# A change to a kernel

A Trainium2 kernel in raw Bass. Each change is traced through the code before it is run; then its result is given, and at the end why.

## The inputs

The reference program's inputs, by name, type and shape:

~~~text
L0_attn_x: float32 [16, 256, 128]
L0_attn_Wqkv: float32 [128, 3072]
L0_attn_Wout: float32 [1024, 128]
L0_attn_bout: float32 [128]
L0_ffn_ln1_w: float32 [128]
L0_ffn_ln2_w: float32 [128]
L0_ffn_wqkv: float32 [192, 128]
L0_ffn_wo: float32 [128, 128]
L0_ffn_gate_w: float32 [8, 128]
L0_ffn_w13: float32 [8, 512, 128]
L0_ffn_w2: float32 [8, 128, 256]
L1_attn_Wq: float32 [128, 1024]
L1_attn_Wk: float32 [128, 1024]
L1_attn_Wv: float32 [128, 1024]
L1_attn_Wg: float32 [128, 1024]
L1_attn_bg: float32 [1024]
L1_attn_Wo: float32 [1024, 128]
L1_attn_ln1_w: float32 [128]
L1_attn_ln1_b: float32 [128]
L1_attn_ln2_w: float32 [128]
L1_attn_ln2_b: float32 [128]
L1_attn_W1: float32 [128, 512]
L1_attn_b1: float32 [512]
L1_attn_W2: float32 [512, 128]
L1_attn_b2: float32 [128]
L1_ffn_Wg: float32 [128, 8]
L1_ffn_bg: float32 [8]
L1_ffn_W1: float32 [8, 128, 512]
L1_ffn_b1: float32 [8, 512]
L1_ffn_W2: float32 [8, 512, 128]
L1_ffn_b2: float32 [8, 128]
~~~

## The kernel

This version passes the check below. Parts that the changes do not touch are left out, as marked.

~~~python
from contextlib import ExitStack
import concourse.bass as bass
import numpy as np
from concourse import mybir
B, N, D = 16, 256, 128
P = 128
NT = N // P
H, DH = 16, 64
NP = H // 2
INNER = H * DH
NHF, NKV, HD = 16, 4, 8
GR = NHF // NKV
E = 8
F0 = 256
F1 = 512
CH = 64
# ... lines 17 to 22 left out
TPE = CAP // P
# ... lines 24 to 33 left out
def uses_in_order(stages):
# ... lines 35 to 43 left out
    def first_z():
        if "P" in stages:
            names.append("zT")
        if "C" in stages:
            names.append("rank1")
        if "P" in stages:
            names.extend(["z00", "z01", "z10", "z11"])
# ... lines 51 to 59 stand in the diff
        names += [f"rq{j}" for j in range(2)] + [f"rs{j}" for j in range(2)] + ["rk", "v9"]
        names += [f"k{t}{c}" for t in range(NT) for c in range(2)]
        over("hT")
        names += [f"sc{n}" for n in range(4)]
        over("gate")
        names += [f"v{t}{c}" for t in range(NT) for c in range(2)]
        tile_step(0)
# ... lines 67 to 86 stand in the diff
        names += ["wo"]
        tile_step(7)
    elif "C" in stages:
# ... lines 90 to 109 left out
        names += ["f0", "f1"]
        tile_step(5)
        names += ["w2"]
# ... lines 113 to 120 stand in the diff
                over("rank")
        if "H" in stages:
            names.append("xT")
# ... lines 124 to 129 left out
    for stages, times in SEGMENTS:
# ... lines 131 to 142 left out
TILE_STEPS = (("tile", "loaded"), ("tile", "out"), ("tile", "stored"))
# ... lines 144 to 150 stand in the diff
    "P": {"act_chain": 4, "dve_chain": 13, "ez_clamped": 2, "acc0_ready": 1, "inA_free": 1, "inA_ready": 1, "kT_ready": 1, "ln1_rstd": 1, "ln1_stat": 1,
# ... lines 152 to 162 left out
def build(nc, A, out, debug=None):
    dt = mybir.dt
    f32, b16 = dt.float32, dt.bfloat16
    ALU, ACT, AX = mybir.AluOpType, mybir.ActivationFunctionType, mybir.AxisListType
    ctx = ExitStack()
    with ctx:
        def sb(name, shape, d=f32):
            return ctx.enter_context(nc.sbuf_tensor(name, shape, d))
        wa = sb("wa", [P, 6400])
        wqkv0 = wa[:, 0:3072]
        wrope = wa[:, 3072:4352].rearrange("p (a n) -> p a n", a=10)
        wout0 = wa[:, 4352:5376].rearrange("p (a n) -> p a n", a=NP)
        woR = wa[:, 5376:5888].rearrange("p (a n) -> p a n", a=GR)
        ropec = wa[:, 5888:6400].rearrange("p (a n) -> p a n", a=2)
        lqkvg = wa[:, 0:4096]
        lwo = wa[:, 4096:5120].rearrange("p (a n) -> p a n", a=NP)
        lw1 = wa[:, 5120:5632]
        lw2 = wa[:, 5632:6144].rearrange("p (a n) -> p a n", a=4)
# ... lines 181 to 187 stand in the diff
        b2b = sb("b2b", [P, D])
        tri = sb("tri", [P, P])
        strict = sb("strict", [P, P])
        tri64 = sb("tri64", [P, CH])
        ident = sb("ident", [P, P])
# ... lines 193 to 199 stand in the diff
        xn = sb("xn", [P, NT, D])
# ... lines 201 to 204 left out
        hT = sb("hT_s", [P, N])
# ... lines 206 to 213 left out
        big = sb("big", [P, 2 * INNER + NT * H * V0 + 2 * INNER])
        reg = sb("reg", [P, 12 * 512])
# ... lines 216 to 248 left out
        s0 = recA[:, 0:NT * D].rearrange("p (t d) -> p t d", t=NT)
# ... lines 250 to 280 left out
        slotf1 = rt[:, 112:114]
# ... lines 282 to 288 stand in the diff
        e_k = reg[:, 2048:4096].rearrange("p (t f) -> p t f", t=NT)
# ... lines 290 to 300 left out
        el = reg[:, 2048:4096].rearrange("p (a n) -> p a n", a=NP)
# ... lines 302 to 304 left out
        kT = reg[:, 4096:6144].rearrange("p (a n) -> p a n", a=NP)
# ... lines 306 to 309 left out
        XR = [nc.dram_tensor(f"rows{h}", (ROWS, D), f32).ap() for h in range(2)]
        YR = [nc.dram_tensor(f"outs{h}", (ROWS, D), f32).ap() for h in range(2)]
# ... lines 312 to 314 left out
        def sem(name):
            if name not in sems:
                sems[name] = ctx.enter_context(nc.semaphore(name))
            return sems[name]
        for b in range(RING):
            sem(f"bank{b}_full"), sem(f"bank{b}_free")
        now = {}
# ... lines 322 to 333 left out
        def bank(use):
            return psum[:, now["plan"][use][0], :]
        def given(name, n=1, by=1):
            before = sum(times * in_body(stages, name) for stages, times in SEGMENTS[:now["n"]])
            return sem(name), now["i"] * (in_body(now["stages"], name) * by) + (before + n) * by
        def signals(name):
            now["count"][name] = now["count"].get(name, 0) + 1
            return sem(name), 1
# ... lines 342 to 346 left out
        def fills(use):
            return sem(f"bank{now['plan'][use][0]}_full"), 1
        def filled(use):
            return sem(f"bank{now['plan'][use][0]}_full"), bank_uses(use, 0)
        def frees(use):
            return sem(f"bank{now['plan'][use][0]}_free"), 1
        def emptied(use):
            return sem(f"bank{now['plan'][use][0]}_free"), bank_uses(use, 0)
        def read_out(use):
            return sem(f"bank{now['plan'][use][0]}_free"), bank_uses(use, 1)
# ... lines 357 to 359 left out
        def kd_b16(i):
            return reg[0:1, i * 512:(i + 1) * 512].bitcast(b16)
# ... lines 362 to 364 left out
        def _(sp):
# ... lines 366 to 368 left out
            def load(dst, src):
                NLOAD[0] += 1
                sp.dma_start(dst, src).then_inc(sem("weights"), 16)
# ... lines 372 to 389 left out
            load(mg[:, :], A["mg"])
# ... lines 391 to 406 stand in the diff
                sp.dma_start(buffer[E * CAP:].rearrange("(p r) d -> p (r d)", p=P), zero_rows[:, 0:10 * D]).then_inc(sem("later_zeros"), 16)
            for s in range(TB):
                sp.sem_inc(sem(f"tile{s}_stored"), 16)
            sp.sem_inc(sem("recA_stored"), 16)
            sp.sem_inc(sem("recC_stored"), 16)
# ... lines 412 to 456 left out
            def last_tiles():
                rows, outs, places = XR[1].rearrange("(j p) d -> j p d", p=P), YR[1].rearrange("(j p) d -> j p d", p=P), []
                def load(j):
                    s, n = j % TF, j // TF
                    sp.wait_ge(*given(f"tile{s}_out", n + 1))
                    where = sp.value_load(tab[0:1, 3, j:j + 1], min_val=0, max_val=ROWS // P - 1)
                    expert = sp.value_load(tab[0:1, 3, NTB + j:NTB + j + 1], min_val=0, max_val=E - 1)
                    places.append(where)
                    sp.dma_start(wF[s], A["wD"][expert]).then_inc(sem(f"tile{s}_loaded"), 16)
                    sp.dma_start(tx[:, s, :], rows[where]).then_inc(sem(f"tile{s}_loaded"), 16)
# ... lines 467 to 491 left out
            def body():
# ... lines 493 to 498 left out
                if now["n"] == 4:
                    sp.wait_ge(*read_out("v11"))
                    sp.dma_start(lqkvg, A["lqkvg"]).then_inc(sem("weights1"), 16)
                if now["n"] == 5:
                    sp.wait_ge(*given("h2_ready"))
                    for dst, name in ((lwo, "lwo"), (lw1, "lw1"), (lw2, "lw2")):
                        sp.dma_start(dst, A[name]).then_inc(sem("weights2"), 16)
                def record_A():
                    if "G" in stages:
                        sp.wait_ge(*given("slots_ready"))
                        sp.dma_start(KA[row("G")], recA[:, :]).then_inc(sem("recA_stored"), 16)
# ... lines 510 to 517 left out
                    tiles("D", place, record)
# ... lines 519 to 551 left out
        def _(g):
# ... lines 553 to 559 left out
            def scatter():
                rows = XR[half("G")]
# ... lines 562 to 577 left out
                g.dma_start(inA[:, :], KA[row("P")]).then_inc(sem("inA_ready"), 16)
# ... lines 579 to 584 left out
                        nc.gpsimd.indirect_dma_start(yg[:, k, t, :], None, YR[half("P")], bass.IndirectOffsetOnAxis(ap=slots_in[:, c:c + 1], axis=0)).then_inc(sem("yg_ready"), 16)
# ... lines 586 to 643 left out
        def _(pe):
            mm = nc.tensor.matmul
            def tr(dst, src, idn=None):
                k = src.shape[0]
                return nc.tensor.transpose(dst, src, ident[0:k, 0:k])
# ... lines 649 to 687 left out
            def z_inputs():
# ... lines 689 to 691 left out
                pe.wait_ge(*emptied("zT"))
                for t in range(NT):
                    tr(bank("zT")[:, t * P:(t + 1) * P], xn1p[:, t, :])
# ... lines 695 to 709 stand in the diff
                if "H" not in now["stages"]:
# ... lines 711 to 715 left out
                last.then_inc(*fills("xT"))
            def gate():
# ... lines 718 to 723 left out
                last.then_inc(*fills("gate"))
            def h2_turned():
                if "G" not in now["stages"]:
                    return
                pe.wait_ge(*given("h2_ready"))
                pe.wait_ge(*emptied("hT"))
# ... lines 730 to 735 stand in the diff
                    for t in range(NT):
                        for c in range(2):
                            pe.wait_ge(*emptied(f"{name}{t}{c}"))
                            mm(bank(f"{name}{t}{c}"), xnT[:, t * P:(t + 1) * P],
                                    wqkv0[:, off + c * 512:off + (c + 1) * 512], start=True, stop=True).then_inc(*fills(f"{name}{t}{c}"))
# ... lines 741 to 764 left out
                def scores_T(part):
# ... lines 766 to 772 left out
                    for g, use in enumerate(uses):
                        rows = slice(32 * g, 32 * g + HD + GR)
                        mm(bank(use), kr[rows, kt * P:(kt + 1) * P], qr[rows, :, t * P:(t + 1) * P],
                           start=(kt != t), stop=True).then_inc(*fills(use))
                def numerators(t):
# ... lines 778 to 780 left out
                    for hh in range(2):
                        for c in range(2):
                            pe.wait_ge(*emptied(f"num{t}{2 * hh + c}"))
                        pe.sem_inc(sem("tiles_open"), 1)
                        for a in range(4):
                            for ch in range(2):
                                tokens = slice(t * P + ch * CH, t * P + (ch + 1) * CH)
                                for c in range(2):
                                    rows = slice(c * DH, (c + 1) * DH)
                                    last = mm(bank(f"num{t}{2 * hh + c}")[ch * CH:(ch + 1) * CH, a * V0:(a + 1) * V0], qt[rows, 4 * hh + a, tokens],
# ... lines 791 to 803 stand in the diff
                    pe.sem_inc(sem("tiles_open"), 1)
# ... lines 805 to 820 left out
                for j in range(4):
                    pe.wait_ge(*emptied(f"q{j}"))
                    for a in range(2):
                        pr = 2 * j + a
# ... lines 825 to 843 left out
                pe.wait_ge(*given("rope_ready"))
                scores(0)
                gate()
                tokens("v", 2 * INNER)
                tile_step(0)
# ... lines 849 to 854 stand in the diff
                    pe.wait_ge(*emptied(f"kv{hh}"))
                    for a in range(4):
                        for t in range(NT):
                            for c in range(2):
                                hd = 2 * (4 * hh + a) + c
                                last = mm(bank(f"kv{hh}")[c * DH:(c + 1) * DH, a * V0:(a + 1) * V0], k_tok[:, t, hd * DH:(hd + 1) * DH],
                                          v_tok[:, t, hd, :], start=(t == 0), stop=(t == NT - 1))
# ... lines 862 to 870 stand in the diff
                scores_T(1)
                scores_T(2)
# ... lines 873 to 889 stand in the diff
                pe.wait_ge(*emptied("wo"))
# ... lines 891 to 893 left out
                last.then_inc(*fills("wo"))
                tile_step(7)
            def first_qk(name, off):
                if "P" not in now["stages"]:
                    return
                for j in range(4):
                    pe.wait_ge(*emptied(f"{name}{j}"))
                    for a in range(2):
                        pr = 2 * j + a
                        last = mm(bank(f"{name}{j}")[:, a * N:(a + 1) * N], lqkvg[:, off + pr * P:off + (pr + 1) * P], xT[:, 1, :], start=True, stop=True)
                    last.then_inc(*fills(f"{name}{j}"))
            def attention1():
                zT = xT[:, 1, :]
                pe.wait_ge(*given("sq_done", 0))
                for j in range(4):
                    pe.wait_ge(*emptied(f"nq{j}"))
# ... lines 910 to 922 stand in the diff
                    pe.wait_ge(*given("at3_ready", t + 1))
                    for c in range(2):
                        pe.wait_ge(*emptied(f"d{t}{c}"))
                        mm(bank(f"d{t}{c}"), identb[:, :], dmask[:, :, :], start=True, stop=False)
                        mm(bank(f"d{t}{c}"), strict[:, :], at3[:, t, c::2, :], start=False, stop=True).then_inc(*fills(f"d{t}{c}"))
                for t in range(NT):
                    for c in range(2):
                        pe.wait_ge(*emptied(f"te{t}{c}"))
                        mm(bank(f"te{t}{c}"), strict[:, :], a_tok[:, t, c * 512:(c + 1) * 512], start=True, stop=True).then_inc(*fills(f"te{t}{c}"))
                for t in range(NT):
                    for c in range(2):
                        pe.wait_ge(*emptied(f"tv{t}{c}"))
                        mm(bank(f"tv{t}{c}"), zT[:, t * P:(t + 1) * P], lqkvg[:, 2 * INNER + c * 512:2 * INNER + (c + 1) * 512], start=True, stop=True).then_inc(*fills(f"tv{t}{c}"))
                tile_step(2)
                pe.wait_ge(*emptied("gate1"))
# ... lines 938 to 943 stand in the diff
                        pe.wait_ge(*emptied(f"s{t}{c}"))
                    pe.sem_inc(sem("tiles_open"), 1)
                    for pr in range(NP):
                        for ch in range(2):
                            cc = t * P + ch * CH
                            for c in range(2):
                                last = mm(bank(f"s{t}{c}")[ch * CH:(ch + 1) * CH, pr * CH:(pr + 1) * CH],
                                          kT[c * DH:(c + 1) * DH, pr, cc:cc + CH], qt[c * DH:(c + 1) * DH, pr, cc:cc + CH],
# ... lines 952 to 971 stand in the diff
                    for n in chunks:
                        pe.wait_ge(*emptied(f"st{n}"))
                    pe.sem_inc(sem("tiles_open"), 1)
                    for hd in range(H):
                        pr, c = hd // 2, hd % 2
# ... lines 977 to 984 left out
                for hh in range(2):
                    for ch in range(2):
                        pe.wait_ge(*emptied(f"o{ch}{hh}"))
                    pe.sem_inc(sem("tiles_open"), 1)
                    for a in range(4):
                        for t in range(NT):
                            for ch in range(2):
                                rows, cols_out = slice(ch * CH, (ch + 1) * CH), slice((2 * a + t) * CH, (2 * a + t + 1) * CH)
# ... lines 993 to 999 left out
                pe.sem_inc(sem("tiles_open"), 1)
                for flip in range(2):
                    for a in range(4):
                        for n in (2, 1, 3):
                            t, ch = n // 2, n % 2
                            for c in range(2):
                                hh, rows = c ^ flip, slice(c * DH, (c + 1) * DH)
                                last = mm(bank(f"o{ch}{hh}")[rows, (2 * a + t) * CH:(2 * a + t + 1) * CH], st[rows, n - 1, 4 * hh + a, :],
                                          el[rows, 4 * hh + a, n * CH:(n + 1) * CH], start=False, stop=(a == 3 and n >= 2))
                                if flip == 1 and a == 3 and n >= 2:
# ... lines 1010 to 1016 stand in the diff
                    for pr in range(NP):
                        last = mm(bank("wo1")[:, t * P:(t + 1) * P], oT1[:, pr, t * P:(t + 1) * P], lwo[:, pr, :], start=(pr == 0), stop=(pr == NP - 1))
                last.then_inc(*fills("wo1"))
# ... lines 1020 to 1042 left out
            def body():
# ... lines 1044 to 1047 left out
                else:
                    if now["n"] == 5:
# ... lines 1050 to 1069 stand in the diff
                    pe.wait_ge(sem("zeros"), ZEROS)
# ... lines 1071 to 1078 left out
        def _(act):
            af = nc.scalar.activation
# ... lines 1081 to 1094 left out
            def tile_step(u):
# ... lines 1096 to 1099 left out
                if u < count:
                    act.wait_ge(*filled(f"tx{u}"))
                    scale = cols[:, 1:2] if "B" in stages else 1.0
# ... lines 1103 to 1121 left out
            def first_q(j):
# ... lines 1123 to 1125 left out
                src = bank(f"lq{j}").rearrange("p (a n) -> p a n", a=2)
# ... lines 1127 to 1135 left out
                act.sem_inc(*signals("kT_ready"))
# ... lines 1137 to 1141 left out
            def z_products(t):
                if "P" not in now["stages"]:
                    return
                for c in range(2):
                    act.wait_ge(*filled(f"z{t}{c}"))
                    af(a_tok[:, t, c * 512:(c + 1) * 512], bank(f"z{t}{c}"), ACT.Exp, scale=-1.0).then_inc(*frees(f"z{t}{c}"))
# ... lines 1148 to 1157 left out
            def h2_turned():
                if "G" not in now["stages"]:
                    return
                act.wait_ge(*filled("hT"))
                af(hT[:, :], bank("hT")[:, 0:N], ACT.Copy, scale=cols[:, 1:2]).then_inc(*frees("hT"))
            def gap_raised():
                if "G" not in now["stages"]:
# ... lines 1165 to 1170 stand in the diff
                    af(e_q[:, 2 * j:2 * j + 2, :], bank(f"q{j}").rearrange("p (a n) -> p a n", a=2), ACT.Exp).then_inc(*signals("eq"))
                    af(qt[:, 2 * j:2 * j + 2, :], bank(f"q{j}").rearrange("p (a n) -> p a n", a=2), ACT.Relu).then_inc(*frees(f"q{j}"))
# ... lines 1173 to 1181 left out
                for t in range(NT):
                    for c in range(2):
                        act.wait_ge(*filled(f"v{t}{c}"))
                        af(v_tok[:, t, 8 * c:8 * c + 8, 0:DH], bank(f"v{t}{c}").rearrange("p (h d) -> p h d", d=DH), ACT.Copy).then_inc(*frees(f"v{t}{c}"))
                tile_step(0)
                tile_step(1)
                def scores_T(part):
# ... lines 1189 to 1207 stand in the diff
                gap_raised()
# ... lines 1209 to 1217 stand in the diff
                tile_step(7)
            def attention1():
                for t in range(NT):
                    act.wait_ge(*given("ez_clamped", 0))
                    af(a_tok[:, t, :], a_tok[:, t, :], ACT.Ln, bias=1.0).then_inc(*signals("a_ready"))
# ... lines 1223 to 1243 left out
                for t in range(NT):
                    for c in range(2):
                        act.wait_ge(*filled(f"te{t}{c}"))
                        af(kd[:, t, c * 512:(c + 1) * 512], bank(f"te{t}{c}"), ACT.Exp, scale=-1.0).then_inc(*frees(f"te{t}{c}"))
                norm1("ln1")
# ... lines 1249 to 1257 stand in the diff
                    act.wait_ge(*filled(f"o{ch}{hh}"))
                    dst = oT1[:, 4 * hh:4 * hh + 4, :].rearrange("p a (t c n) -> p a t c n", t=NT, c=2)[:, :, :, ch, :]
                    af(dst, bank(f"o{ch}{hh}").rearrange("p (a t n) -> p a t n", a=4, t=NT), ACT.Copy).then_inc(*frees(f"o{ch}{hh}"))
# ... lines 1261 to 1284 left out
            def body():
# ... lines 1286 to 1289 left out
                else:
# ... lines 1291 to 1296 stand in the diff
                            gap_raised()
# ... lines 1298 to 1313 left out
                checked()
# ... lines 1315 to 1321 stand in the diff
                    segment(n, 0)
# ... lines 1323 to 1328 left out
        def _(dve):
# ... lines 1330 to 1352 left out
            def tok(ap):
                return ap.rearrange("p (t d) -> p t d", t=NT)
# ... lines 1355 to 1372 left out
                    v.tensor_tensor(g, g, h[:, 0:2, :], ALU.mult).then_inc(*signals("dve_chain"))
# ... lines 1374 to 1389 left out
                v.tensor_tensor(ranked, out8[:, 0:2, :], state.to_broadcast([P, NT, E]), ALU.add).then_inc(*signals("dve_chain"))
# ... lines 1391 to 1394 left out
                    v.tensor_tensor(picked, one_hot, ranked, ALU.mult).then_inc(*signals("dve_chain"))
                    dve.wait_ge(*chained("dve_chain"))
                    v.tensor_reduce(dst, picked, AX.X, ALU.add).then_inc(*signals("dve_chain"))
# ... lines 1398 to 1456 left out
                v.tensor_tensor(gated, acc[:, :, :], s0_in, ALU.mult).then_inc(*signals("dve_chain"))
                dve.wait_ge(*chained("dve_chain"))
                dve.wait_ge(*given("sg_ready"))
                v.tensor_tensor(gated, gated, sg[:, :, :], ALU.mult).then_inc(*signals("dve_chain"))
# ... lines 1461 to 1490 left out
                v.tensor_copy(x1T[:, :], bank("zT")[:, 0:N]).then_inc(*signals("dve_chain"))
                v.tensor_scalar(xT[:, 1, :], bank("zT")[:, N:2 * N], cols[:, 2:3], cols[:, 40:41], ALU.mult, ALU.add).then_inc(*frees("zT"))
# ... lines 1493 to 1507 left out
                    v.scalar_tensor_tensor(out=xr[:, t, :], in0=xn[:, t, :], scalar=1.0, in1=xn[:, t, :], op0=ALU.mult, op1=ALU.mult).then_inc(*signals("dve_chain"))
# ... lines 1509 to 1544 left out
                v.tensor_copy(small[:, 160:176], bank("gate")[:, 0:NT * E]).then_inc(*frees("gate"))
            def choose():
# ... lines 1547 to 1559 left out
                v.tensor_tensor(gap, m8[:, :, 0:2], m8[:, :, 0:1].to_broadcast([P, NT, 2]), ALU.subtract).then_inc(*signals("lg_ready"))
                v.tensor_copy(idf, idx8[:, :, :]).then_inc(*signals("dve_chain"))
                dve.wait_ge(*chained("dve_chain"))
                for k in range(2):
# ... lines 1564 to 1569 stand in the diff
                dve.wait_ge(*chained("dve_chain"))
                v.reciprocal(gsum, gsum).then_inc(*signals("dve_chain"))
                dve.wait_ge(*chained("dve_chain"))
                v.tensor_tensor(gwA, gap, gsum.rearrange("p (t o) -> p t o", o=1).to_broadcast([P, NT, 2]), ALU.mult).then_inc(*signals("dve_chain"))
                dve.wait_ge(*chained("dve_chain"))
            def attention0():
# ... lines 1576 to 1597 left out
                def divided(t):
                    for pair in range(2):
                        dn = small[:, 304 + 8 * pair:312 + 8 * pair]
                        for j in (2 * pair, 2 * pair + 1):
# ... lines 1602 to 1604 left out
                            v.tensor_scalar(den, nm[:, :, DH], 1e-6, None, ALU.add).then_inc(*signals("dve_chain"))
# ... lines 1606 to 1608 left out
                        for j in (2 * pair, 2 * pair + 1):
                            nm = bank(f"num{t}{j}")[:, 0:4 * V0].rearrange("p (a v) -> p a v", v=V0)
# ... lines 1611 to 1616 stand in the diff
                queries(0)
# ... lines 1618 to 1629 left out
                v.tensor_tensor(qr, rp[:, 0:4, :], rp[:, 4:8, :], ALU.add).then_inc(*signals("dve_chain"))
                dve.wait_ge(*read_out("rk"))
                v.scalar_tensor_tensor(out=kr[:, :], in0=kr[:, :], scalar=cols[:, 43:44], in1=krs, op0=ALU.add, op1=ALU.add).then_inc(*signals("rope_ready"))
# ... lines 1633 to 1649 left out
                for hh in range(2):
                    dve.wait_ge(*filled(f"kv{hh}"))
                    v.tensor_copy(kvb[:, 4 * hh:4 * hh + 4, :], bank(f"kv{hh}")[:, 0:4 * V0].rearrange("p (a v) -> p a v", v=V0)).then_inc(*frees(f"kv{hh}"))
                tile_step(2)
# ... lines 1654 to 1659 stand in the diff
                head_norm()
# ... lines 1661 to 1663 left out
                for t in range(NT):
                    dve.wait_ge(*filled(f"pn{t}"))
                    dve.wait_ge(*given("rden_ready", t + 1))
# ... lines 1667 to 1679 stand in the diff
                tile_step(7)
            def attention1():
                dve.wait_ge(*given("rows1_free"))
                v.tensor_copy(xn1[:, :, :], xn1p[:, :, :]).then_inc(*signals("dve_chain"))
# ... lines 1684 to 1689 left out
                    v.tensor_reduce(am, a_tok[:, t, :].rearrange("p (h d) -> p h d", d=DH), AX.X, ALU.add).then_inc(*signals("dve_chain"))
# ... lines 1691 to 1698 left out
                v.tensor_reduce(small[:, 96:128], ks_row.rearrange("p (h d) -> p h d", d=DH), AX.X, ALU.add).then_inc(*signals("dve_chain"))
# ... lines 1700 to 1710 left out
                v.tensor_copy(x1_out, x1[:, :, :]).then_inc(*signals("dve_chain"))
# ... lines 1712 to 1749 left out
                        v.tensor_tensor(st[:, n, :, :], st[:, n - 1, :, :], cd[:, :, n:n + 1].to_broadcast([P, NP, DH]), ALU.mult).then_inc(*signals("dve_chain"))
# ... lines 1751 to 1765 left out
                v.tensor_copy(idf, idx8[:, :, :]).then_inc(*signals("dve_chain"))
                dve.wait_ge(*chained("dve_chain"))
                v.tensor_tensor(oh1, io, idf[:, :, 0:1].to_broadcast([P, NT, E]), ALU.is_equal).then_inc(*signals("dve_chain"))
# ... lines 1769 to 1788 left out
                v.tensor_tensor(y2[:, :, :], y2[:, :, :], b2bb, ALU.add).then_inc(*signals("dve_chain"))
# ... lines 1790 to 1802 left out
                v.tensor_tensor(y, y, mixed[h][:, m, :], ALU.mult).then_inc(*signals("dve_chain"))
                dve.wait_ge(*chained("dve_chain"))
                v.tensor_tensor(y, y, x1_in, ALU.add).then_inc(*signals("out_ready"))
            def body():
# ... lines 1807 to 1810 left out
                else:
                    last = "F" in now["stages"]
# ... lines 1813 to 1818 stand in the diff
                    for u in range(tiles_in(now["stages"])[0] + 2):
# ... lines 1820 to 1839 left out
            def first_constants():
# ... lines 1841 to 1846 left out
                bg_whole, rest = big[0:1, 0:INNER], big[0:1, INNER:2 * INNER]
                step(v.tensor_copy(kd_b16(0), bg_whole))
                step(v.tensor_tensor(rest, bg_whole, kd_b16(0), ALU.subtract))
# ... lines 1850 to 1856 stand in the diff
                restart(0)
                restart(1)
            for n, (stages, times) in enumerate(SEGMENTS):
# ... lines 1860 to 1874 left out
    I = {k: np.asarray(v) for k, v in inputs.items()}
# ... lines 1876 to 1934 left out
    A = {n: nc.dram_tensor(f"in_{n}", a.shape, mybir.dt.from_np(a.dtype), kind="ExternalInput").ap() for n, a in arrays.items()}
# ... lines 1936 to 1939 left out
~~~

## The check

Each version is built for the chip and then run in the instruction-level simulator with its race detector on. The run must end, and the outputs must be finite and agree with the reference within bounds. A version can fail by a data race, a semaphore race, a deadlock, NaN or inf, wrong values, a read of memory that it has not written, or a refusal by the build. The simulator fills memory that was never written with NaN and refuses most reads of bytes that still belong to an earlier tile. The race detector takes semaphore waits and drains, with what follows from them, as order. Queue order serves between TensorE's matmuls and transposes, except in the row-tile case below; on another engine it does not order a compute instruction's write after an earlier compute instruction's read, whatever the distance. It also counts as data races, when nothing orders them, two engines on one PSUM bank and 32-partition quadrant, reads included; two matmuls from different row tiles of one tiling mode into one bank and quadrant; and two Pool instructions in which different Q7 cores both read or both write the same 16 partitions, the cores being counted from each operand's start partition. A wait on an engine's compute instruction covers its earlier compute instructions. Most reads of SBUF or PSUM bytes last written under another tensor's name are refused, padding included.

## Change 1, to the kernel above

~~~diff
--- before.py
+++ after.py
@@ -51,9 +51,9 @@
     def first_qk(name):
         if "P" in stages:
             names.extend([f"{name}{j}" for j in range(4)])
-    def over(name):
+    def over(*late):
         if "G" in stages:
-            names.append(name)
+            names.extend(late)
     if "A" in stages:
         names += ["rT"]
         names += [f"q{j}" for j in range(4)]
@@ -67,20 +67,23 @@
         tile_step(1)
         names += ["mT0"]
         names += [f"sc{n}" for n in range(4, 8)]
+        over("oT00", "oT01")
         names += [f"kv{j}" for j in range(2)]
         names += [f"e{n}" for n in range(4)]
         tile_step(2)
+        over("oT10", "oT11")
         names += [f"sc{n}" for n in range(8, 12)]
         names += [f"num0{j}" for j in range(4)]
+        over("s0")
         names += ["mT1"]
         names += [f"num1{j}" for j in range(4)]
         tile_step(3)
         names += [f"e{n}" for n in range(4, 12)]
         over("rank")
         tile_step(4)
-        names += ["oT00", "oT01", "pn0", "pd0", "oT10", "oT11"]
+        names += ["pn0", "pd0"]
         tile_step(5)
-        names += ["pn1", "pd1", "s0"]
+        names += ["pn1", "pd1"]
         if "H" in stages:
             names.append("xT")
         tile_step(6)
@@ -113,8 +116,7 @@
         tile_step(6)
         tile_step(7)
     else:
-        over("hT")
-        over("gate")
+        over("hT", "gate", "oT00", "oT01", "oT10", "oT11", "s0")
         for u in range(tiles_in(stages)[0] + 2):
             tile_step(u)
             if u == 1:
@@ -144,7 +146,7 @@
 PER = {
     "H": {"act_chain": 2, "dve_chain": 6, "ln0_rstd": 1, "ln0_stat": 1, "rms0_rstd": 1, "rms0_stat": 1, "x_ready": 1, "xn_ready": 1,
           "xnT_ready": 1, "xr_ready": 1, "x_free": 1},
-    "A": {"dve_chain": 21, "ek": 4, "eq": 4, "k0_part": 3, "k0_ready": 1, "rden_ready": 2, "q0_part": 3, "q0_ready": 1, "rope_ready": 1, "x2_ready": 1},
+    "A": {"dve_chain": 21, "ek": 4, "eq": 4, "k0_part": 3, "k0_ready": 1, "rden_ready": 2, "q0_part": 3, "q0_ready": 1, "rope_ready": 1, "x2_ready": 1, "o_ready": 2},
     "G": {"act_chain": 3, "counted": 1, "dve_chain": 14, "eg_ready": 1, "h2_free": 1, "h2_ready": 1, "lg_ready": 1, "recA_stored": 1, "rms2_rstd": 1, "scattered": 1, "slots_ready": 1},
     "L": {},
     "B": {"act_chain": 2 * TB, "dve_chain": TB, **{f"{name}{s}_{what}": 1 for s in range(TB) for name, what in TILE_STEPS}, **{f"tile{s}_gated": 1 for s in range(TB)}},
@@ -181,7 +183,7 @@
         boutb = sb("boutb", [P, D])
         wv9 = sb("wv9", [P, NKV * HD])
         gateT = sb("gateT", [P, E])
-        bg3 = sb("bg3", [P, INNER], b16)
+        bg3 = sb("bg3", [3, INNER], b16)
         mg = sb("mg", [P, E])
         cols = sb("cols", [P, 48])
         bgb = sb("bgb", [P, E])
@@ -193,7 +195,7 @@
         identb = sb("identb", [P, P], b16)
         cmask = sb("cmask", [P, 3, P], b16)
         dmask = sb("dmask", [P, 8, CH], b16)
-        ones3 = sb("ones3", [P, P], b16)
+        ones3 = sb("ones3", [3, P], b16)
         samehead = sb("samehead", [P, P])
         iota8 = sb("iota8", [P, E])
         x = sb("x", [P, NT, D])
@@ -282,7 +284,7 @@
         k_tok = big[:, 0:2 * INNER].rearrange("p (t f) -> p t f", t=NT)
         v_tok = big[:, 2 * INNER:2 * INNER + NT * H * V0].rearrange("p (t h v) -> p t h v", t=NT, v=V0)
         o_tok = big[:, 2 * INNER + NT * H * V0:].rearrange("p (t f) -> p t f", t=NT)
-        oT = big[:, 0:2 * INNER].rearrange("p (a n) -> p a n", a=NP)
+        oT = reg[:, 0:2048].rearrange("p (a n) -> p a n", a=NP)
         a_tok = o_tok
         pT = pts[:, :].rearrange("p (n k) -> p n k", n=12)
         e_q = reg[:, 0:2048].rearrange("p (a n) -> p a n", a=NP)
@@ -391,16 +393,14 @@
             load(bgb[:, :], A["bgm"].partition_broadcast(P))
             load(b2b[:, :], A["b2"].partition_broadcast(P))
             load(dmask[:, :, :], A["dmask"])
-            for g in range(4):
-                load(ones3[32 * g:32 * g + 3, :], A["ones3"])
+            load(ones3[:, :], A["ones3"])
             load(tri[:, :], A["tri"])
             load(strict[:, :], A["strict"])
             load(tri64[:, :], A["tri64"])
             load(samehead[:, :], A["samehead"])
             sp.wait_ge(sem("bg_split"), 1)
             for i in range(3):
-                for g in range(4):
-                    sp.dma_start(bg3[32 * g + i:32 * g + i + 1, :], kd_b16(i)).then_inc(sem("bg3_ready"), 16)
+                sp.dma_start(bg3[i:i + 1, :], kd_b16(i)).then_inc(sem("bg3_ready"), 16)
             sp.sem_inc(sem("stored"), 16)
             sp.wait_ge(sem("zeros"), ZEROS)
             for buffer in XR + YR:
@@ -695,15 +695,14 @@
                 for t in range(NT):
                     last = tr(bank("zT")[:, N + t * P:N + (t + 1) * P], xz[:, t, :])
                 last.then_inc(*fills("zT"))
-            def z_products():
+            def z_products(t):
                 if "P" not in now["stages"]:
                     return
-                places = [(t, c) for t in range(NT) for c in range(2)]
-                for g, (t, c) in enumerate(places):
+                if t == 0:
+                    pe.wait_ge(*read_out("zT"))
+                for c in range(2):
                     pe.wait_ge(*emptied(f"z{t}{c}"))
-                    mm(bank(f"z{t}{c}"), ones3[32 * g:32 * g + 3, :], bg3[32 * g:32 * g + 3, c * 512:(c + 1) * 512], start=True, stop=False)
-                pe.wait_ge(*read_out("zT"))
-                for t, c in places:
+                    mm(bank(f"z{t}{c}"), ones3[:, :], bg3[:, c * 512:(c + 1) * 512], start=True, stop=False)
                     mm(bank(f"z{t}{c}"), xT[:, 1, t * P:(t + 1) * P], lqkvg[:, 3 * INNER + c * 512:3 * INNER + (c + 1) * 512],
                        start=False, stop=True).then_inc(*fills(f"z{t}{c}"))
             def head():
@@ -730,6 +729,24 @@
                 for t in range(NT):
                     last = tr(bank("hT")[:, t * P:(t + 1) * P], h2[:, t, :])
                 last.then_inc(*fills("hT"))
+            def outputs_turned(t):
+                if "G" not in now["stages"]:
+                    return
+                pe.wait_ge(*given("o_ready", t - 1))
+                for c in range(2):
+                    pe.wait_ge(*emptied(f"oT{t}{c}"))
+                    for a in range(4):
+                        last = tr(bank(f"oT{t}{c}")[:, a * P:(a + 1) * P], o_tok[:, t, (4 * c + a) * P:(4 * c + a + 1) * P])
+                    last.then_inc(*fills(f"oT{t}{c}"))
+            def linear_output():
+                if "G" not in now["stages"]:
+                    return
+                pe.wait_ge(*emptied("s0"))
+                pe.wait_ge(*read_out("oT11"))
+                for t in range(NT):
+                    for pr in range(NP):
+                        last = mm(bank("s0")[:, t * P:(t + 1) * P], oT[:, pr, t * P:(t + 1) * P], wout0[:, pr, :], start=(pr == 0), stop=(pr == NP - 1))
+                last.then_inc(*fills("s0"))
             def attention0():
                 xnT, h1T = xT[:, 0, :], xT[:, 1, :]
                 def tokens(name, off):
@@ -791,13 +808,6 @@
                                               kvb[rows, 4 * hh + a, :], start=True, stop=True)
                                     if a == 3 and ch == 1:
                                         last.then_inc(*fills(f"num{t}{2 * hh + c}"))
-                def outputs_turned(t):
-                    pe.wait_ge(*read_out(f"num{t}3"))
-                    for c in range(2):
-                        pe.wait_ge(*emptied(f"oT{t}{c}"))
-                        for a in range(4):
-                            last = tr(bank(f"oT{t}{c}")[:, a * P:(a + 1) * P], o_tok[:, t, (4 * c + a) * P:(4 * c + a + 1) * P])
-                        last.then_inc(*fills(f"oT{t}{c}"))
                 def weighted(t):
                     pe.wait_ge(*emptied(f"pn{t}"))
                     pe.wait_ge(*emptied(f"pd{t}"))
@@ -849,6 +859,7 @@
                 tile_step(1)
                 maxima(0)
                 scores(1)
+                outputs_turned(0)
                 pe.wait_ge(*given("k0_ready"))
                 pe.wait_ge(*read_out("v11"))
                 for hh in range(2):
@@ -862,9 +873,11 @@
                     last.then_inc(*fills(f"kv{hh}"))
                 scores_T(0)
                 tile_step(2)
+                outputs_turned(1)
                 scores(2)
                 pe.wait_ge(*given("q0_ready"))
                 numerators(0)
+                linear_output()
                 maxima(1)
                 numerators(1)
                 tile_step(3)
@@ -873,17 +886,9 @@
                 if "G" in now["stages"]:
                     rank("rank", "counted", chosen)
                 tile_step(4)
-                outputs_turned(0)
                 weighted(0)
-                outputs_turned(1)
                 tile_step(5)
                 weighted(1)
-                pe.wait_ge(*emptied("s0"))
-                pe.wait_ge(*read_out("oT11"))
-                for t in range(NT):
-                    for pr in range(NP):
-                        last = mm(bank("s0")[:, t * P:(t + 1) * P], oT[:, pr, t * P:(t + 1) * P], wout0[:, pr, :], start=(pr == 0), stop=(pr == NP - 1))
-                last.then_inc(*fills("s0"))
                 head()
                 tile_step(6)
                 pe.wait_ge(*read_out("pn1"))
@@ -910,13 +915,11 @@
                     for a in range(2):
                         last = mm(bank(f"nq{j}")[:, a * N:(a + 1) * N], samehead[:, :], sqT[:, 2 * j + a, :], start=True, stop=True)
                     last.then_inc(*fills(f"nq{j}"))
-                pe.wait_ge(*given("kT_ready", 0))
                 for t in range(NT):
                     for c in range(2):
                         pe.wait_ge(*emptied(f"tk{t}{c}"))
-                        for a in range(4):
-                            last = tr(bank(f"tk{t}{c}")[:, a * P:(a + 1) * P], kT[:, 4 * c + a, t * P:(t + 1) * P])
-                        last.then_inc(*fills(f"tk{t}{c}"))
+                        mm(bank(f"tk{t}{c}"), zT[:, t * P:(t + 1) * P], lqkvg[:, INNER + c * 512:INNER + (c + 1) * 512],
+                           start=True, stop=True).then_inc(*fills(f"tk{t}{c}"))
                 tile_step(0)
                 tile_step(1)
                 for t in range(NT):
@@ -938,6 +941,7 @@
                 for t in range(NT):
                     last = mm(bank("gate1")[:, t * E:(t + 1) * E], x1T[:, t * P:(t + 1) * P], mg[:, :], start=True, stop=True)
                 last.then_inc(*fills("gate1"))
+                pe.wait_ge(*given("kT_ready", 0))
                 pe.wait_ge(*given("qn_ready"))
                 for t in range(NT):
                     for c in range(2):
@@ -952,20 +956,12 @@
                                           start=True, stop=True)
                                 if pr == NP - 1 and ch == 1:
                                     last.then_inc(*fills(f"s{t}{c}"))
-                for hh in range(2):
-                    for ch in range(2):
-                        pe.wait_ge(*emptied(f"la{2 * hh + ch}"))
-                    pe.sem_inc(sem("tiles_open"), 1)
-                    for a in range(4):
+                for j in range(4):
+                    pe.wait_ge(*emptied(f"la{j}"))
+                    for a in range(2):
                         for t in range(NT):
-                            for c in range(2):
-                                f0 = (2 * (4 * hh + a) + c) * DH
-                                for ch in range(2):
-                                    rows = slice(ch * CH, (ch + 1) * CH)
-                                    last = mm(bank(f"la{2 * hh + ch}")[c * DH:(c + 1) * DH, (2 * a + t) * CH:(2 * a + t + 1) * CH], a_tok[rows, t, f0:f0 + DH],
-                                              tri[rows, rows], start=True, stop=True)
-                                    if a == 3 and t == NT - 1 and c == 1:
-                                        last.then_inc(*fills(f"la{2 * hh + ch}"))
+                            last = mm(bank(f"la{j}")[:, a * N + t * P:a * N + (t + 1) * P], a_tok[:, t, (2 * j + a) * P:(2 * j + a + 1) * P], tri[:, :], start=True, stop=True)
+                    last.then_inc(*fills(f"la{j}"))
                 pe.wait_ge(*given("kd_ready"))
                 pe.wait_ge(*read_out("tv11"))
                 for chunks in ((0, 1), (2,)):
@@ -1010,7 +1006,8 @@
                                     last.then_inc(*fills(f"o{ch}{hh}"))
                 z_inputs()
                 rank("rank1", "counted1", chosen1)
-                z_products()
+                z_products(0)
+                z_products(1)
                 pe.wait_ge(*read_out("o11"))
                 pe.wait_ge(*emptied("wo1"))
                 for t in range(NT):
@@ -1050,20 +1047,24 @@
                         pe.wait_ge(sem("weights1"), 16)
                     h2_turned()
                     gate()
+                    outputs_turned(0)
+                    outputs_turned(1)
+                    linear_output()
                     for u in range(tiles_in(now["stages"])[0] + 2):
                         tile_step(u)
                         if "G" in now["stages"] and u == 1:
                             rank("rank", "counted", chosen)
                     head()
                     z_inputs()
-                    z_products()
+                    z_products(0)
+                    z_products(1)
                     first_qk("lq", 0)
                     first_qk("lk", INNER)
                 if now["n"] == 5:
                     pe.wait_ge(sem("weights2"), 16 * 3)
                 if now["n"] == 1:
                     pe.wait_ge(sem("weights"), 16 * NLOAD[0])
-                    pe.wait_ge(sem("bg3_ready"), 192)
+                    pe.wait_ge(sem("bg3_ready"), 48)
             for n, (stages, times) in enumerate(SEGMENTS):
                 if n == 1:
                     pe.wait_ge(sem("first_weights"), 16 * NFIRST[0])
@@ -1165,6 +1166,16 @@
                     return
                 act.wait_ge(*given("lg_ready"))
                 af(gap, gap, ACT.Exp).then_inc(*signals("eg_ready"))
+            def outputs_turned(t):
+                if "G" not in now["stages"]:
+                    return
+                act.wait_ge(*given("q0_ready", 1 if "A" in now["stages"] else 0))
+                act.sem_inc(sem("act_turn"), 1)
+                for c in range(2):
+                    act.wait_ge(*filled(f"oT{t}{c}"))
+                    src = bank(f"oT{t}{c}").rearrange("p (a n) -> p a n", a=4)
+                    ins = af(oT[:, 4 * c:4 * c + 4, t * P:(t + 1) * P], src, ACT.Copy)
+                    ins.then_inc(*frees(f"oT{t}{c}"))
             def attention0():
                 for j in range(4):
                     act.wait_ge(*filled(f"q{j}"))
@@ -1189,19 +1200,15 @@
                     for n in range(4 * part, 4 * part + 4):
                         act.wait_ge(*filled(f"e{n}"))
                         af(pT[:, n, :], bank(f"e{n}"), ACT.Exp, scale=float(HD) ** -0.5).then_inc(*frees(f"e{n}"))
-                def outputs_turned(t):
-                    for c in range(2):
-                        act.wait_ge(*filled(f"oT{t}{c}"))
-                        src = bank(f"oT{t}{c}").rearrange("p (a n) -> p a n", a=4)
-                        ins = af(oT[:, 4 * c:4 * c + 4, t * P:(t + 1) * P], src, ACT.Copy)
-                        ins.then_inc(*frees(f"oT{t}{c}"))
                 def inverse(t):
                     act.wait_ge(*filled(f"pd{t}"))
                     af(rden[:, t, :, :], bank(f"pd{t}").rearrange("p (r n) -> p r n", r=GR), ACT.Ln).then_inc(*frees(f"pd{t}"))
                     act.wait_ge(*read_out(f"pd{t}"))
                     af(rden[:, t, :, :], rden[:, t, :, :], ACT.Exp, scale=-1.0).then_inc(*signals("rden_ready"))
+                outputs_turned(0)
                 scores_T(0)
                 tile_step(2)
+                outputs_turned(1)
                 tile_step(3)
                 scores_T(1)
                 scores_T(2)
@@ -1209,9 +1216,7 @@
                 tile_step(4)
                 if "H" in now["stages"]:
                     rstd("rms0", small[:, 6:8], small[:, 8:10], 1.0 / D, eps)
-                outputs_turned(0)
                 inverse(0)
-                outputs_turned(1)
                 tile_step(5)
                 inverse(1)
                 tile_step(6)
@@ -1249,9 +1254,7 @@
                 tile_step(2)
                 for j in range(4):
                     act.wait_ge(*filled(f"la{j}"))
-                    hh, ch = j // 2, j % 2
-                    dst = el[:, 4 * hh:4 * hh + 4, :].rearrange("p a (t c n) -> p a t c n", t=NT, c=2)[:, :, :, ch, :]
-                    af(dst, bank(f"la{j}").rearrange("p (a t n) -> p a t n", a=4, t=NT), ACT.Exp, scale=-1.0).then_inc(*frees(f"la{j}"))
+                    af(el[:, 2 * j:2 * j + 2, :], bank(f"la{j}").rearrange("p (a n) -> p a n", a=2), ACT.Exp, scale=-1.0).then_inc(*frees(f"la{j}"))
                 tile_step(3)
                 norm1("ln1b")
                 for ch, hh in ((0, 0), (0, 1), (1, 0), (1, 1)):
@@ -1291,6 +1294,8 @@
                     last = "F" in now["stages"]
                     gate_norm()
                     h2_turned()
+                    outputs_turned(0)
+                    outputs_turned(1)
                     for u in range(tiles_in(now["stages"])[0] + 2):
                         tile_step(u)
                         if u == 1:
@@ -1315,7 +1320,7 @@
             for n, (stages, times) in enumerate(SEGMENTS):
                 if n == 1:
                     act.wait_ge(sem("first_weights"), 16 * NFIRST[0])
-                    act.wait_ge(sem("bg3_ready"), 192)
+                    act.wait_ge(sem("bg3_ready"), 48)
                 if n == 11:
                     act.preload_act_table_set("silu_and_others")
                 if times == 1:
@@ -1564,6 +1569,12 @@
                     v.tensor_tensor(oh[:, k, :, :], io, idf[:, :, k:k + 1].to_broadcast([P, NT, E]), ALU.is_equal).then_inc(*signals("dve_chain"))
                 dve.wait_ge(*chained("dve_chain"))
                 v.tensor_tensor(chosen[:, :, :], oh[:, 0, :, :], oh[:, 1, :, :], ALU.add).then_inc(*signals("counted"))
+            def linear_output():
+                if "G" not in now["stages"]:
+                    return
+                dve.wait_ge(*filled("s0"))
+                v.tensor_tensor(s0[:, :, :], tok(bank("s0")[:, 0:N]), boutb[:, :].rearrange("p (o d) -> p o d", o=1).to_broadcast([P, NT, D]), ALU.add).then_inc(*frees("s0"))
+                dve.wait_ge(*read_out("s0"))
             def weights_given():
                 dve.wait_ge(*given("eg_ready"))
                 v.tensor_reduce(gsum, gap, AX.X, ALU.add).then_inc(*signals("dve_chain"))
@@ -1611,6 +1622,8 @@
                             ot = o_tok[:, t, 512 * pair:512 * (pair + 1)].rearrange("p (a c v) -> p a c v", a=4, c=2)[:, :, j % 2, :]
                             rb = dn[:, 4 * (j % 2):4 * (j % 2) + 4].rearrange("p (a o) -> p a o", o=1).to_broadcast([P, 4, DH])
                             v.tensor_tensor(ot, nm[:, :, 0:DH], rb, ALU.mult).then_inc(*frees(f"num{t}{j}"))
+                    dve.wait_ge(*read_out(f"num{t}3"))
+                    dve.sem_inc(*signals("o_ready"))
                 v.tensor_copy(xk[:, :, :], xn[:, :, :]).then_inc(*signals("dve_chain"))
                 dve.wait_ge(*filled("rT"))
                 v.tensor_scalar(xT[:, 1, :], bank("rT")[:, 0:N], cols[:, 0:1], None, ALU.mult).then_inc(*frees("rT"))
@@ -1654,6 +1667,7 @@
                 maxima(2)
                 maxima_added(1)
                 divided(0)
+                linear_output()
                 divided(1)
                 tile_step(3)
                 choose()
@@ -1667,13 +1681,11 @@
                     v.tensor_tensor(aT[:, :, t * P:(t + 1) * P], bank(f"pn{t}").rearrange("p (r n) -> p r n", r=GR), rden[:, t, :, :], ALU.mult).then_inc(*frees(f"pn{t}"))
                     if t == 0:
                         tile_step(5)
-                dve.wait_ge(*filled("s0"))
-                if "G" in now["stages"]:
-                    dve.wait_ge(*given("recA_stored", 2, 16))
-                v.tensor_tensor(s0[:, :, :], tok(bank("s0")[:, 0:N]), boutb[:, :].rearrange("p (o d) -> p o d", o=1).to_broadcast([P, NT, D]), ALU.add).then_inc(*frees("s0"))
                 head_turned()
                 tile_step(6)
                 dve.wait_ge(*filled("wo"))
+                if "G" in now["stages"]:
+                    dve.wait_ge(*given("recA_stored", 2, 16))
                 v.tensor_tensor(x2[:, :, :], xk[:, :, :], tok(bank("wo")[:, 0:N]), ALU.add).then_inc(*frees("wo"))
                 dve.wait_ge(*read_out("wo"))
                 dve.sem_inc(*signals("x2_ready"))
@@ -1813,6 +1825,7 @@
                     h2_scaled()
                     gate_taken()
                     choose()
+                    linear_output()
                     rows_given()
                     if now["n"] == 5:
                         table(0, 1)
@@ -1850,7 +1863,7 @@
                 step(v.tensor_copy(kd_b16(1), rest))
                 step(v.tensor_tensor(rest, rest, kd_b16(1), ALU.subtract))
                 v.tensor_copy(kd_b16(2), rest).then_inc(sem("bg_split"), 1)
-                dve.wait_ge(sem("bg3_ready"), 192)
+                dve.wait_ge(sem("bg3_ready"), 48)
                 dve.wait_ge(sem("first_weights"), 16 * NFIRST[0])
                 dve.wait_ge(sem("zeros"), ZEROS)
                 v.memset(v_tok[:, :, :, DH:V0], 1.0).then_inc(sem("ones_ready"), 1)
~~~

### Trace

1. The diff, hunk by hunk.
- Use order: `oT00..oT11` and `s0` become G uses, placed mid-A in combined bodies and at the start of the `else` body.
- `PER`: A gains `o_ready` 2.
- `bg3` and `ones3` shrink from 128 to 3 partitions; their DMAs drop from 4 copies to 1, so `bg3_ready` goes from 192 to 48.
- `oT` moves from `big[:, 0:2048]` to `reg[:, 0:2048]`, the bytes of `e_q`.
- PE: `z_products(t)` is split by t. `outputs_turned` and `linear_output` become G functions, run one body later than the A that fills `o_tok`.
- PE: `tk` becomes a matmul on `zT`; the `kT_ready` wait moves down. `la` becomes full 128-row matmuls on `tri`.
- ACT: `outputs_turned` waits for `q0_ready` and bumps `act_turn`; the `la` evacuation is reshaped.
- DVE: `o_ready` is signalled in `divided`, `linear_output` is added, and the `recA_stored` wait moves from before `s0` to before `x2`.

2. `bg3_ready`: three DMAs of 16 make 48, and PE, ACT and DVE all wait for 48. Each engine needs the total only. `ones3[:, :]` and `bg3[:, c*512:...]` both start at partition 0 with K=3, and all three rows are loaded. The old four row groups are gone, and with them any concern about different row tiles in these products. Closed.

3. `o_ready` counts. `divided(t)` ends with `dve.wait_ge(*read_out(f"num{t}3"))` then `dve.sem_inc(*signals("o_ready"))`, twice per A body, matching `PER`. PE waits `given("o_ready", t - 1)`. If m A bodies came before, `before` plus the loop term is 2m, so t=0 waits for 2m-1 and t=1 for 2m. For m=1 these are 1 and 2; for m=5, 9 and 10; after the final A body the same form applies with A absent. Those are the first and second halves of the previous body. Closed.

4. Could `o_tok` be overwritten before it is turned? In body i, PE turns both halves before `numerators(0)`. DVE writes `ot` only after a `num` bank is filled. PE completes in order, so that fill covers the transposes. `a_tok` is the same memory: in the `else` body ACT writes it in `z_products` after a `z` fill, which PE issues after `linear_output()`. Closed.

5. Can `oT` in `reg[:, 0:2048]` collide with `e_q`? ACT writes it after `act.wait_ge(*given("q0_ready", 1 if "A" in now["stages"] else 0))`, the point at which the query numerators are finished and which PE also takes before `numerators(0)`. The next `e_q` write follows a `q{j}` fill of the next body, later in PE order than the `s0` matmuls. `linear_output` on PE waits `read_out("oT11")`; the ACT evacuations run in order, each signalled on the writing instruction, and a wait on the last covers the rest. The producer of `q0_ready` stands in left-out lines, so a cycle through it cannot be excluded or shown. Nothing printed makes it depend on the `e` banks that ACT now drains later.

6. Is `s0` written over a `recA` still being stored? In body i DVE writes `s0` before `slots_ready`, so this body's store cannot have begun. The previous body's store was awaited by DVE through `given("recA_stored", 2, 16)` ahead of `x2` whenever G ran there. The seed increment supplies the extra 16. `x2` is still held until this body's store is over. Closed.

7. `tk` and `la`. `lqkvg[:, INNER + c*512:...]` gives token-major keys into the same 512 columns that the transposes filled; `zT` is also live for `tv` afterwards. For `la`, `el[:, 2*j:2*j+2, :]` covers pairs 2j and 2j+1 and 256 tokens, matching the bank. Equality with the former chunked sum needs `tri` to be zero between the 64-token chunks; the host array is in left-out lines. The full-width use of `strict` for `te` and `d`, both chunked quantities, suggests that form. No fault is shown.

8. Weight lifetime in the added G work. `linear_output` reads `wout0`, which is `wa[:, 4352:5376]`. Which loads land there? `lqkvg` is `wa[:, 0:4096]`, disjoint. `lwo` is `wa[:, 4096:5120]` and overlaps 4352:5120. `lw1` is `wa[:, 5120:5632]` and overlaps 5120:5376. SP issues them as `if now["n"] == 5: sp.wait_ge(*given("h2_ready"))`, followed at once by the `dma_start` calls on `lwo`, `lw1`, `lw2`.

9. Does G run in segment 5? `given("h2_ready")` demands one increment beyond all earlier segments. PE in segment 5 waits `pe.wait_ge(sem("weights2"), 16 * 3)`, which needs those DMAs, so the increment must come in segment 5 itself; `h2_ready` belongs to G. The PE and DVE code for `n == 5` also sits in the `else` body, so A is not there. Hence segment 5 turns and projects the last A body's outputs.

10. Order in that segment. PE runs `h2_turned()`, whose first wait is the same `h2_ready`; then `gate()`, `outputs_turned(0)`, `outputs_turned(1)`, and `linear_output()`, whose 16 matmuls read `wout0[:, pr, :]`. SP is released by the same `h2_ready` and waits on nothing from `s0`. Could `h2_ready` itself follow the projection? No: PE needs `h2_ready` before it can reach `linear_output`, so the signal precedes the reads. The PE wait on `weights2` stands after all of them and does not order the reads before the DMA. Before this diff the last `s0` matmuls were in segment 4's A body, ahead of `x2`, so the wait sufficed; the moved read has outgrown it.

11. The write by DMA and the read by PE of columns 4352 to 5375 are therefore unordered. The bytes may also be wrong, but the detector flags the pair first. Nothing found earlier shows a certain build refusal, NaN or semaphore fault.

12. Ranking: the `lwo`/`lw1` loads against the `wout0` reads in segment 5 are certain to be unordered on every schedule. The unseen `q0_ready` producer and the `tri` contents are only possible faults. The forecast is a data race in SBUF on `wa`.

Verdict before the run: it fails with a data race (chance of passing: 5 in 100).

### Result

The version failed with a data race.

~~~text
RaceCondition: Single-core race (core 0)
READ(wa) without proper synchronization with prior op WRITE(wa) that updates weights2 to 16, but this READ only waited on weights2 >= 0. The prior op is SDMA packets on HWDGE queue of SP (qSPDynamicHW) engines 0,1,2,3,4,5,6,7,8,9,10,11,12,13,14,15 (#279 on engine 0).
Prior Instruction I-864 :  SP DMACopy wait:S[h2_ready]>=16 out=[dt.float32@wa_set+4096:[[6400, 128], [1, 1024]]] in=[dt.float32@in_lwo_set:[[1024, 128], [1, 1024]]] queue=qSPDynamicHW mode=Copy oob_is_err=True cce_op=AluOpType.bypass single_packet=False ant_dge_precooked=True  update:S[weights2]+=16
Current Instruction I-5013 :  PE Matmult wait:S[bank1_free]>=159 out=[dt.float32@psum_set+1024:[[4096, 128], [1, 128]]] in=[dt.float32@wa_set+4352:[[6400, 128], [1, 128]], dt.float32@reg_set:[[6144, 128], [1, 128]]] start_tensor_calc=True stop_tensor_calc=False tile_size=(128, 128) tile_position=(0, 0) 
~~~

## Trying a fix

Steps 8 to 10 found it: I-864, the `lwo` load at wa+4096, waits only for h2_ready>=16, and PE's I-5013 reads `wout0` at wa+4352 with weights2 >= 0. SP must also await the `s0` fill, whose signal covers all sixteen matmuls; one wait guards all three loads.

~~~diff
--- before.py
+++ after.py
@@ -502,4 +502,5 @@
                 if now["n"] == 5:
                     sp.wait_ge(*given("h2_ready"))
+                    sp.wait_ge(*filled("s0"))
                     for dst, name in ((lwo, "lwo"), (lw1, "lw1"), (lw2, "lw2")):
                         sp.dma_start(dst, A[name]).then_inc(sem("weights2"), 16)
~~~

The `s0` fill is signalled by the last projection matmul, so no `wout0` read can follow the loads. The next fill of that bank comes after DVE frees it, hence after the counted increment. PE needs `weights2` only at the body's end, so no printed cycle arises. SP now stands longer before these three loads. The larger risk is a hidden second fault, in the `q0_ready` order or the contents of `tri`. Chance of passing: 78 in 100.

The patched version passed the check.

The pass confirms that the wait on the `s0` fill removes the race and closes no cycle; the patched version was not run on a chip. It cures the fault, because the loads now follow the last `wout0` read. It gives up the overlap of those loads with the gate and projection work. `lw2`, at columns 5632 to 6143, shares no byte with `wout0` and could be issued before the new wait.

## Why change 1 failed

A DMA's write and PE's read of the same SBUF bytes need an order between them, which semaphore waits give; the checker found none here. In the passing kernel the `s0` matmuls stood in A's body, before `wo` and `x2`, so the next body's `h2_ready` came after them. A chip could be harmed too: by the Trainium skill's page "Trainium Architecture — The Big Picture", engines synchronise only through semaphores, so layer-1 weights could replace `wout0` before it is read. How often is not known.

The trace in hindsight. The forecast was right, and steps 8 to 10 decided it. Recounted: 2 × 8 = 16 matmuls; 3 × 16 = 48 for `bg3_ready`; `o_ready` waits of 2m-1 and 2m; overlaps 4352:5120 and 5120:5376. Step 5's claim that `q0_ready` is where "the query numerators are finished" is a guess over left-out lines, as is step 7's reading of `tri` from `strict`. The patched version keeps both as they were and passes, so in the simulator the `q0_ready` wait does not deadlock and the outputs with the new `la` products stay within the bounds. Nothing about the chip follows from that pass.

To carry over. When a change moves a read to a later point, list every write, DMA loads included, to the bytes it reads, under any view, and check that each write meant to follow the read is still ordered after it. A signal that used to follow the read may now come before it.
